# A change to a kernel

A Trainium2 kernel in raw Bass. Each change is traced through the code before it is run; then its result is given, and at the end why.

## The inputs

From the reference program:

~~~python
kernel_name = 'mk_gnn_resnorm_d1_gnn_r8_3e2c7a'
_drawn_inputs = setup_inputs
def setup_inputs(seed: int=0):
    np.random.seed(seed)
    _w = jnp.asarray
    def _rec_inputs():
        import jax
        import jax.numpy as jnp
        _gk = jax.random.key(seed)
        x = -0.000202 + 1 * jax.random.normal(jax.random.fold_in(_gk, 1), (12500, 128), jnp.float32)
        _s = jax.random.randint(jax.random.fold_in(_gk, 2), (200000,), 0, 12500, jnp.int32)
        _d = jax.random.randint(jax.random.fold_in(_gk, 3), (200000,), 0, 12500, jnp.int32)
        _loop = jnp.arange(12500, dtype=jnp.int32)
        src = jnp.concatenate([_s, _d, _loop])
        dst = jnp.concatenate([_d, _s, _loop])
        _o = jnp.argsort(dst, stable=True)
        src = src[_o]
        dst = dst[_o]
        return (x, src, dst)
    x, src, dst = _rec_inputs()
    def _L0_gnn_setup():
        import jax, jax.numpy as jnp
        import numpy as np
        N_NODES = 6250
        N_EDGES = 100000
        DIM = 128
        ATTN_DIM = 64
        key = jax.random.key(seed)
        ks = jax.random.split(key, 8)
        X = jax.random.normal(ks[0], (N_NODES, DIM), dtype=jnp.float32)
        edge_index = jax.random.randint(ks[1], (2, N_EDGES), 0, N_NODES, dtype=jnp.int64)
        s = 1.0 / np.sqrt(DIM)
        sa = 1.0 / np.sqrt(ATTN_DIM)
        Wq = jax.random.uniform(ks[2], (DIM, ATTN_DIM), jnp.float32, -s, s)
        Wk = jax.random.uniform(ks[3], (DIM, ATTN_DIM), jnp.float32, -s, s)
        Wphi = jax.random.uniform(ks[4], (ATTN_DIM,), jnp.float32, -sa, sa)
        Wy_w = jax.random.uniform(ks[5], (DIM, DIM), jnp.float32, -s, s)
        Wy_b = jax.random.uniform(ks[6], (DIM,), jnp.float32, -s, s)
        We = jax.random.uniform(ks[7], (ATTN_DIM, DIM), jnp.float32, -sa, sa)
        return {'X': X, 'edge_index': edge_index, 'Wq': Wq, 'Wk': Wk, 'Wphi': Wphi, 'Wy_w': Wy_w, 'Wy_b': Wy_b, 'We': We}
    _L0_gnn_all = _L0_gnn_setup()
    _L0_gnn_in = {k: v for k, v in _L0_gnn_all.items() if k in ('Wq', 'Wk', 'Wphi', 'Wy_w', 'Wy_b', 'We')}
    del _L0_gnn_all
    return {'x': x, 'src': src, 'dst': dst, 'L0_gnn_Wq': _L0_gnn_in['Wq'], 'L0_gnn_Wk': _L0_gnn_in['Wk'], 'L0_gnn_Wphi': _L0_gnn_in['Wphi'], 'L0_gnn_Wy_w': _L0_gnn_in['Wy_w'], 'L0_gnn_Wy_b': _L0_gnn_in['Wy_b'], 'L0_gnn_We': _L0_gnn_in['We']}
def setup_inputs(seed=0):
    import zlib
    import numpy as np
    out = dict(_drawn_inputs(seed))
    spreads = {}
    factors = {}
    for name, (base, spread) in spreads.items():
        noise = np.random.default_rng([zlib.crc32(name.encode()), seed]).standard_normal(out[name].shape)
        drawn = base * np.exp(spread * noise) if base else spread * noise
        out[name] = jnp.asarray(drawn.astype(out[name].dtype))
    for name, factor in factors.items():
        out[name] = (out[name] * factor).astype(out[name].dtype)
    return out
~~~

## The kernel

This version passes the check below. Parts that the changes do not touch are left out, as marked.

~~~python
import concourse.bass as bass
from concourse import mybir
from contextlib import ExitStack
PARTS = 128
COLS = 64
UNIT = 16
QUAD = 4
UNITS_PER_ROW = COLS // UNIT
CHUNK = 16
SORT_CHUNK = 28
QUADS_PER_CHUNK = CHUNK // QUAD
LOOSE_BOUND = 30.0
FAR = 65536.0
ENGINES = ("sync", "gpsimd", "vector", "scalar", "tensor")
class Line:
    def __init__(self, engine, sem):
        self.engine, self.sem, self.n = engine, sem, 0
    def after(self):
        if self.n:
            self.engine.wait_ge(self.sem, self.n)
    def did(self, made):
        made.then_inc(self.sem, 1)
        self.n += 1
def gnn_program(nc, x, src, dst, Wq, Wk, Wphi, Wy_w, Wy_b, We, out):
    f32, i32, u32 = mybir.dt.float32, mybir.dt.int32, mybir.dt.uint32
    bf16, f16 = mybir.dt.bfloat16, mybir.dt.float16
    ALU, ACT, AX = mybir.AluOpType, mybir.ActivationFunctionType, mybir.AxisListType
    N, D = x.shape
    E = src.shape[0]
    A = Wq.shape[1]
    NB = -(-N // PARTS)
    LAST = N - (NB - 1) * PARTS
    NT = -(-E // PARTS)
    EW = E // PARTS
    EREST = E - EW * PARTS
    ROW = A + D
    SUMS = D + A + 1
    SLOT = ROW + A + 1
    PB = 4
    assert PB * NB <= 512
    TPG = min(NT, (PARTS * COLS - NB * (UNIT - 1)) // PARTS // PB * PB)
    NG = -(-NT // TPG)
    g_tiles = [min(TPG, NT - g * TPG) for g in range(NG)]
    GAP = UNIT - 1 + PARTS - 1
    max_tiles = (E + NB * GAP) // PARTS
    NTS = -(-max_tiles // CHUNK) * CHUNK
    NQD = NTS // QUAD
    LIST = NTS * PARTS
    MAPC = 32
    assert NTS <= PARTS * MAPC and N + 1 < 1 << 14 and NB * (UNIT - 1) < PARTS * COLS // 2
    NBL = 8
    NBH = -(-NB // NBL)
    assert TPG * NBL <= 512
    GB = 4
    NE = NB + 1
    UPG = PARTS * UNITS_PER_ROW
    NQ = -(-NB // GB)
    XR = 4
    TX = 4
    MANY = 1 << 20
    NHC = -(-TPG // SORT_CHUNK)
    assert SORT_CHUNK % PB == 0
    QUADS = SORT_CHUNK // PB
    UNIT_BITS, TILE_BITS = UNIT.bit_length() - 1, PARTS.bit_length() - 1
    assert UNIT == 1 << UNIT_BITS and PARTS == 1 << TILE_BITS
    table = nc.dram_tensor("table", (N + 1, ROW), f32).ap()
    slist = nc.dram_tensor("sorted_list", (LIST + PARTS * COLS, 1), i32).ap()
    lolist = nc.dram_tensor("src_in_block_list", (NTS, PARTS), bf16).ap()
    ctx = ExitStack()
    def sb(where, name, shape, dt):
        return where.enter_context(nc.sbuf_tensor(name, shape, dt))
    def sem(name):
        return ctx.enter_context(nc.semaphore(name))
    with ctx:
        bank = [ctx.enter_context(nc.psum_tensor(f"bank{i}", [PARTS, 512], f32)) for i in range(8)]
# ... lines 76 to 79 left out
        before = sb(ctx, "before", [PARTS, PARTS], bf16)
# ... lines 81 to 88 left out
        BOUND, NSHIFT, RMAX, GMAX, EPS9, TMP = (stat[:, i:i + 1] for i in range(6))
        passes = sb(ctx, "passes", [1, 1], i32)
        used = sb(ctx, "tiles_used", [1, 1], i32)
        q3 = sb(ctx, "q_parts", [PARTS, NB * 3 * A], bf16)
# ... lines 93 to 95 left out
        def fence(e, name, n):
            e.drain().then_inc(fences[name], 1)
            for other in ENGINES:
                if other != name:
                    e.wait_ge(fences[other], n)
        def spread(col, n, m):
            return col.rearrange("p (a m) -> p a m", a=1).to_broadcast([PARTS, n, m])
# ... lines 103 to 125 left out
        ZU = max(z for z in range(1, 129) if LIST // PARTS % z == 0)
# ... lines 127 to 141 left out
        COUNT, TURNED = [bank[4], bank[5]], [bank[6], bank[7]]
        PLANS = [(n, g0, min(PB, NG - g0)) for n, g0 in enumerate(range(0, NG, PB))]
        TOTS, BASES = [bank[0], bank[1]], [bank[2], bank[3]]
        STEPS = NG + 7
# ... lines 146 to 148 left out
        def v3(ap, m):
            return ap[:, 0:m * NB].rearrange("p (g b) -> p g b", b=NB)
        def plans_at(j, lag):
            return [p_ for p_ in PLANS if p_[1] + p_[2] - 1 + 3 + lag == j]
        def q_split(i):
            b0 = i * GB
            n = min(GB, NB - b0)
            return b0, n, n if b0 + n < NB or LAST == PARTS else n - 1
        def x_loads(i):
            return 16 * sum((q_split(k)[2] > 0) + (q_split(k)[2] < q_split(k)[1]) for k in range(i % XR, i + 1, XR))
# ... lines 159 to 172 left out
        def gpsimd_early(e):
            e.iota(row1[:, :], [[1, PARTS]], base=1, channel_multiplier=0, allow_small_or_imprecise_dtypes=True).then_inc(iotas_made, 1)
            e.iota(part[:, :], [[0, 1]], base=1, channel_multiplier=1, allow_small_or_imprecise_dtypes=True).then_inc(iotas_made, 1)
            e.memset(zeros[:, :], 0).then_inc(zeros_made, 1)
            e.iota(rowt[:, :, :], [[1, max(NBH, NBL)], [0, TPG]], base=0, channel_multiplier=0,
                   allow_small_or_imprecise_dtypes=True).then_inc(rows_made, 1)
            e.iota(rowbc[:, :, :, :], [[0, QUADS], [1, NB], [0, PB]], base=0, channel_multiplier=0,
                   allow_small_or_imprecise_dtypes=True).then_inc(rows_made, 1)
            e.iota(row1s[:, :, :, :], [[0, QUADS], [1, PARTS], [0, PB]], base=1, channel_multiplier=0,
                   allow_small_or_imprecise_dtypes=True)
            e.iota(row1t[:, :, :, :], [[0, QUADS], [1, COLS], [0, PB]], base=1, channel_multiplier=0,
                   allow_small_or_imprecise_dtypes=True)
        ALL_EDGES = 16 * (4 if EREST else 2)
        def vector_early(e, line):
# ... lines 187 to 207 left out
            S_, D_ = srcs[:, :], dsts[:, :]
# ... lines 209 to 260 left out
        def scalar_early(e):
            def table_x(i):
                r0, r1 = N * i // TX, N * (i + 1) // TX
                e.dma_start(table[1 + r0:1 + r1, A:ROW], x[r0:r1, :]).then_inc(table_x_stored, 16)
            e.wait_ge(block_int, 1)
            e.activation(blk[:, :], tmp, ACT.Copy).then_inc(block_made, 1)
            e.wait_ge(high_int, 1)
            e.activation(blk_hi[:, :], high, ACT.Copy).then_inc(high_made, 1)
            e.wait_ge(edges_loaded, ALL_EDGES)
            e.activation(dsts[:, :], dsts[:, :], ACT.Copy, scale=256.0, bias=257.0).then_inc(dst_scaled, 1)
            e.wait_ge(rec_hi_int, 1)
            e.activation(rec_hi[:, :], tmp, ACT.Copy)
# ... lines 273 to 275 left out
            for i in range(STEPS):
                g = i - 3
                if 0 <= g < NG:
                    T = g_tiles[g]
# ... lines 280 to 285 left out
                if 0 <= g < NG:
                    T = g_tiles[g]
# ... lines 288 to 291 left out
                for n, g0, m in plans_at(i, 1):
                    e.wait_ge(totals_sum, n + 1)
                    if n >= 2:
                        e.wait_ge(starts_made, n - 1)
                    e.activation(toti[:, n % 2, 0:m, :], v3(TOTS[n % 2], m), ACT.Copy, bias=float(UNIT - 1)).then_inc(totals_out, 1)
                for n, g0, m in plans_at(i, 3):
                    e.wait_ge(base_split, n + 1)
# ... lines 299 to 308 left out
        def tensor_early(e):
            e.wait_ge(consts_made, 1)
            for i in range(STEPS):
                g = i - 3
                if 0 <= g < NG:
                    T = g_tiles[g]
# ... lines 315 to 322 left out
                if 0 <= g < NG:
                    T, C = g_tiles[g], COUNT[g % 2]
# ... lines 325 to 330 left out
                for n, g0, m in plans_at(i, 1):
# ... lines 332 to 334 left out
                    if n >= 2:
                        e.wait_ge(totals_out, n - 1)
                    e.matmul(TOTS[k][:, 0:m * NB], ones[0:TPG, :], flat_c, start=True, stop=True).then_inc(totals_sum, 1)
                    if n >= 2:
                        e.wait_ge(base_int_made, n - 1)
                    e.matmul(BASES[k][0:TPG, 0:m * NB], before[0:TPG, 0:TPG], flat_c, start=True, stop=True).then_inc(bases_sum, 1)
        early.close()
        plan = ExitStack()
# ... lines 343 to 362 left out
        COLB, TOTROW, TOT, BASE = bank[4], bank[5], bank[6], bank[7]
        GH = 512 // (2 * UNITS_PER_ROW)
        DEST = [bank[4]]
# ... lines 366 to 370 left out
        XSTEPS = NQ + XR + 2
        DEST_FROM = 8
        DPS = -(-NG // (XSTEPS - DEST_FROM))
        def dests_at(i):
            return [g for g in range((i - DEST_FROM) * DPS, (i - DEST_FROM + 1) * DPS) if i >= DEST_FROM and g < NG]
# ... lines 376 to 391 left out
        def gpsimd_plan(e):
            e.iota(unit_row[:, :], [[1, UPG]], base=0, channel_multiplier=0, allow_small_or_imprecise_dtypes=True).then_inc(numbers_made, 1)
            e.iota(unit_no[:, :], [[UNIT, UNITS_PER_ROW]], base=0, channel_multiplier=COLS,
                   allow_small_or_imprecise_dtypes=True).then_inc(numbers_made, 1)
            e.iota(tile_no[:, :], [[1, MAPC]], base=0, channel_multiplier=MAPC, allow_small_or_imprecise_dtypes=True).then_inc(numbers_made, 1)
        def scalar_plan(e):
            for i in range(XSTEPS):
                k = i - (XR - 1)
                if 0 <= k < NQ:
                    n = q_split(k)[1]
                    e.wait_ge(x_turned, k + 1)
                    if k >= 2:
                        e.wait_ge(kq_made, k - 1)
                    e.activation(xT[:, k % 2, 0:n * PARTS], bank[k % 2][:, 0:n * PARTS], ACT.Copy).then_inc(xT_made, 1)
                k = i - XR
                if 0 <= k < NQ:
# ... lines 408 to 426 left out
        def tensor_plan(e):
# ... lines 428 to 431 left out
            for i in range(XSTEPS):
# ... lines 433 to 453 left out
                if i == 5:
                    e.wait_ge(col_tiles_made, 1)
                    e.matmul(BASE[0:NB, 0:1], beforef[0:NB, 0:NB], colp[0:NB, 2:3], start=True, stop=True).then_inc(tiles_before, 1)
                    e.matmul(TOTROW[:, 0:NB], cupto[0:NB, NG - 1:NG].to_broadcast([NB, PARTS]), identf[0:NB, 0:NB], start=True, stop=True).then_inc(row_totals, 1)
                if i == 6:
                    e.wait_ge(deltas_made, 1)
                    e.matmul(TOT[0:NE, 0:NG], minus[0:NB, 0:NE], cdelta[0:NB], start=True, stop=True).then_inc(steps_sum, 1)
                if i == DEST_FROM:
                    e.wait_ge(step_parts, 1)
# ... lines 463 to 564 left out
        FLATS = 2
# ... lines 566 to 572 left out
        PL, OUTP = [bank[0], bank[1], bank[2], bank[3], bank[4], bank[7]], [bank[5], bank[6]]
# ... lines 574 to 577 left out
        def chunks_in(g):
            return -(-g_tiles[g] // SORT_CHUNK)
        def pieces(m):
            return [p_ for p_ in ((0, m // PB, PB), (m // PB, 1, m % PB)) if p_[1] and p_[2]]
        def quads_of(col, q, nq, w, n):
            if nq == 1:
                return col[:, q * PB:q * PB + w].rearrange("p (q a j) -> p q a j", q=1, a=1).to_broadcast([PARTS, 1, n, w])
            return col[:, q * PB:(q + nq) * PB].rearrange("p (q a j) -> p q a j", a=1, j=PB).to_broadcast([PARTS, nq, n, w])
        def chunk_no(g, c):
            return sum(chunks_in(k) for k in range(g)) + c
        def batches(g, c):
            end = min(g_tiles[g], (c + 1) * SORT_CHUNK)
            return [(t0, min(PB, end - t0)) for t0 in range(c * SORT_CHUNK, end, PB)]
# ... lines 591 to 621 left out
        def sync_sort(e):
            for g in range(NG):
                if g >= FLATS:
                    e.wait_ge(placed, batches_to[g - FLATS])
                for part_ in range(2):
                    e.dma_start(flat[part_:part_ + 1, g % FLATS, 0:g_tiles[g], :], base[0:g_tiles[g], part_, g, :]).then_inc(flat_loaded[g % FLATS], 16)
            for r in range(min(FLATS, NG)):
                e.wait_ge(flat_loaded[r], 32 * len(range(r, NG, FLATS)))
        def vector_sort(e, line):
            for what, g, c in sort_steps():
# ... lines 632 to 652 left out
                elif what == "place":
                    if g >= 2:
                        e.wait_ge(places_split, g - 1)
                    for t0, mt in batches(g, c):
                        b = batch_no[g, t0]
                        e.wait_ge(placed, b + 1)
                        e.tensor_reduce(pos[:, g % 2, t0:t0 + mt], PL[b % len(PL)][:, 0:mt * NB].rearrange("p (t b) -> p t b", b=NB),
                                        AX.X, ALU.max).then_inc(places_reduced, 1)
                elif what == "hot":
                    if g >= 2:
# ... lines 663 to 671 left out
                elif what == "split":
                    T = g_tiles[g]
# ... lines 674 to 699 left out
        def tensor_sort(e):
            for what, g, c in sort_steps():
                n = chunk_no(g, c)
                k = n % 2
                if what == "place":
# ... lines 705 to 707 left out
                    for t0, mt in batches(g, c):
                        b = batch_no[g, t0]
                        o = PL[b % len(PL)][:, 0:mt * NB]
                        if b >= len(PL):
                            e.wait_ge(places_reduced, b - len(PL) + 1)
                        h0 = t0 - c * SORT_CHUNK
                        e.matmul(o, ones[0:2, :], flat[:, g % FLATS, t0:t0 + mt, :], start=True, stop=False)
                        e.matmul(o, before_far[:, :], hot[:, g % 2, c, h0 // PB, :, 0:mt].rearrange("p b t -> p t b"), start=False, stop=True).then_inc(placed, 1)
                elif what == "add":
                    T, O = g_tiles[g], OUTP[g % 2]
# ... lines 718 to 724 left out
        def gpsimd_sort(e):
            for g in range(NG):
                e.wait_ge(group_merged, g + 1)
                if g:
                    e.wait_ge(units_moved, 16 * UNITS_PER_ROW * g)
                for j in range(UNITS_PER_ROW):
                    o = g * UNITS_PER_ROW + j
                    e.indirect_dma_start(slist, bass.IndirectOffsetOnAxis(ap=dest[:, o:o + 1].bitcast(u32), axis=0),
                                         sortd[:, g, j * UNIT:(j + 1) * UNIT], None).then_inc(units_moved, 16)
            e.wait_ge(units_moved, 16 * UNITS_PER_ROW * NG)
        late.close()
        sort.close()
        main = ExitStack()
        sums = sb(main, "block_sums", [PARTS, NB * SUMS], f32)
        lists = ExitStack()
        gidx = sb(lists, "dst_rows", [PARTS, NTS], i32)
        lo = sb(lists, "src_in_block", [PARTS, NTS], bf16)
        score = sb(lists, "scores", [PARTS, NTS], f32)
        RING, LOB = 5, 3
        slot = sb(lists, "gathered", [PARTS, RING, QUAD, SLOT], f32)
        oh = sb(lists, "src_onehots", [PARTS, 2, QUADS_PER_CHUNK, PARTS, QUAD], bf16)
        lob = sb(lists, "src_in_block_rows", [PARTS, LOB, CHUNK * PARTS], bf16)
        ohT = sb(lists, "src_onehots_T", [PARTS, 2, CHUNK * PARTS], bf16)
        ohw = sb(lists, "weighted_onehots", [PARTS, 3, QUAD, PARTS], f32)
        ephi = sb(lists, "e_times_phi", [PARTS, 2, QUAD, A], f32)
        wexp = sb(lists, "edge_weight", [PARTS, 3, QUAD], f32)
        row1c = sb(lists, "row_1_to_128_quad", [PARTS, PARTS, QUAD], bf16)
        part0 = sb(lists, "partition_number_from_0", [PARTS, 1], f32)
        rows_sb = sums[:, 0:-(-NTS // PARTS) * PARTS]
        lows_i = sums[:, -(-NTS // PARTS) * PARTS:2 * -(-NTS // PARTS) * PARTS].bitcast(i32)
        lows_b = sums[:, 2 * -(-NTS // PARTS) * PARTS:3 * -(-NTS // PARTS) * PARTS].bitcast(bf16)
        vi = score[:, :].bitcast(i32)
        NR = -(-NTS // PARTS)
        rw, rrest = NTS // PARTS, NTS % PARTS
        half = NR // 2 * PARTS
        LB = [bank[4], bank[5], bank[6], bank[7]]
        LOADS = list(range(0, NR, 4))
        rows_cleared, list_loaded = sem("rows_cleared"), sem("list_loaded")
# ... lines 763 to 765 left out
        def sync_lists(e):
            flat = slist[0:LIST, :].rearrange("(t a) u -> t (a u)", a=PARTS)
            if rrest:
                e.wait_ge(rows_cleared, 1)
                e.dma_start(rows_sb[0:rrest, rw * PARTS:NR * PARTS].bitcast(i32), flat[rw * PARTS:NTS, :]).then_inc(list_loaded, 16)
            if rw:
                e.dma_start(rows_sb[:, 0:rw * PARTS].rearrange("p (k e) -> p k e", e=PARTS).bitcast(i32),
                            flat[0:rw * PARTS, :].rearrange("(k p) e -> p k e", p=PARTS)).then_inc(list_loaded, 16)
            e.wait_ge(row0_stored, 16)
# ... lines 775 to 778 left out
            if rrest:
                e.dma_start(lolist[rw * PARTS:NTS, :], lv[0:rrest, rw, :]).then_inc(lows_stored, 16)
            e.wait_ge(lows_stored, LIST_DMAS)
        LIST_DMAS = 16 * ((rrest > 0) + (rw > 0))
        def list_width(i):
            return min(min(4, NR - i) * PARTS, NTS - i * PARTS)
        def vector_lists(e, line):
            if rrest:
                e.memset(rows_sb[:, rw * PARTS:NR * PARTS], 0.0).then_inc(rows_cleared, 1)
            e.wait_ge(list_loaded, LIST_DMAS)
            e.tensor_scalar(lows_i, rows_sb.bitcast(i32), 255, None, ALU.bitwise_and).then_inc(lows_masked, 1)
            e.wait_ge(lows_masked, 1)
            e.tensor_copy(rows_sb[:, half:], rows_sb[:, half:].bitcast(i32)).then_inc(rows_float_vector, 1)
            for n, i in enumerate(LOADS):
                if n % 2 == 0:
                    w = list_width(i)
                    e.wait_ge(list_turned, n + 1)
                    e.tensor_copy(vi[:, i * PARTS:i * PARTS + w], LB[n % 4][:, 0:w]).then_inc(list_out_vector, 1)
            e.wait_ge(list_out_vector, (len(LOADS) + 1) // 2)
            e.wait_ge(list_out_scalar, len(LOADS) // 2)
            line.did(e.tensor_scalar(gidx[:, :], vi, 8, None, ALU.logical_shift_right))
            line.after()
            e.tensor_scalar(vi, vi, 255, None, ALU.bitwise_and).then_inc(low_kept, 1)
            e.wait_ge(low_kept, 1)
            line.did(e.tensor_copy(lo[:, :], vi))
            line.did(e.tensor_scalar(part0[:, :], part[:, :], 0.0, None, ALU.add))
            line.did(e.memset(slot[:, :, :, SLOT - 1:SLOT], 1.0))
        def gpsimd_lists(e):
            e.iota(row1c[:, :, :], [[1, PARTS], [0, QUAD]], base=1, channel_multiplier=0, allow_small_or_imprecise_dtypes=True)
        def scalar_lists(e):
            e.wait_ge(list_loaded, LIST_DMAS)
            e.wait_ge(lows_masked, 1)
            if half:
                e.activation(rows_sb[:, 0:half], rows_sb[:, 0:half].bitcast(i32), ACT.Copy).then_inc(rows_float_scalar, 1)
            for n, i in enumerate(LOADS):
                if n % 2:
                    w = list_width(i)
                    e.wait_ge(list_turned, n + 1)
                    e.activation(vi[:, i * PARTS:i * PARTS + w], LB[n % 4][:, 0:w], ACT.Copy).then_inc(list_out_scalar, 1)
            e.activation(lows_b[:, 0:NR * PARTS], lows_i, ACT.Copy).then_inc(lows_made, 1)
            e.wait_ge(table_x_stored, 16 * TX)
        def tensor_lists(e):
# ... lines 821 to 823 left out
            for n, i in enumerate(LOADS):
                if n >= 4:
                    if n % 2:
                        e.wait_ge(list_out_scalar, n // 2 - 1)
                    else:
                        e.wait_ge(list_out_vector, n // 2 - 1)
                for j in range(min(4, NR - i)):
                    made = e.transpose(LB[n % 4][:, j * PARTS:(j + 1) * PARTS], rows_sb[:, (i + j) * PARTS:(i + j + 1) * PARTS], identf[:, :])
                made.then_inc(list_turned, 1)
        gathered = [sem(f"gathered_{i}") for i in range(RING)]
        lows_loaded = [sem(f"src_in_block_rows_loaded_{i}") for i in range(LOB)]
        sums_cleared_vector, sums_cleared_pool = sem("sums_cleared_vector"), sem("sums_cleared_pool")
        onehots_made, onehots_T_made = sem("src_onehots_made"), sem("src_onehots_T_made")
        queried, added_qk, tanh_made = sem("queried"), sem("added_qk"), sem("tanh_made")
        times_phi, scored, weights_made, weighted = sem("times_phi"), sem("scored"), sem("weights_made"), sem("weighted")
        totalled, accumulated = sem("totalled"), sem("accumulated")
        row_max, core_max, shift_made, eps_made = sem("row_max"), sem("core_max"), sem("shift_made"), sem("eps_made")
        steps_over = {k: sem(f"steps_over_{k}") for k in ENGINES}
        arrive = {k: sem(f"pass_over_{k}") for k in ENGINES if k != "sync"}
        leave = {k: sem(f"pass_next_{k}") for k in ENGINES if k != "sync"}
        pass_sems = [*gathered, *lows_loaded, sums_cleared_vector, sums_cleared_pool, onehots_made, onehots_T_made, queried, added_qk, tanh_made,
                     times_phi, scored, weights_made, weighted, totalled, accumulated, row_max, core_max, shift_made, eps_made, *steps_over.values()]
        QK, SM = [bank[0], bank[1]], [bank[4], bank[5], bank[6], bank[7]]
        H3 = NB * SUMS // 3
        NC = NTS // CHUNK
        SURE = min(NC, -(-NT // CHUNK))
        TAIL = 5
        def block_registers(e, name):
            return [e.alloc_register(f"{name}{i}") for i in range(CHUNK)]
        def load_blocks(e, regs, which, t):
            p_, c_ = t // MAPC, t % MAPC
            e.load(regs, bmap[p_:p_ + 1, which, c_:c_ + CHUNK])
        def in_parts(e, part_of_pass, used_tiles, landed):
            def more(c):
                end = c * QUADS_PER_CHUNK
                if c == NC:
                    part_of_pass(end, end + TAIL, end)
                    if landed:
                        landed(end)
                    return
                with e.If(used_tiles > c * CHUNK):
                    part_of_pass(end, end + QUADS_PER_CHUNK, end + QUADS_PER_CHUNK)
                    more(c + 1)
                with e.Else():
                    part_of_pass(end, end + TAIL, end)
                    if landed:
                        landed(end)
            part_of_pass(0, SURE * QUADS_PER_CHUNK, SURE * QUADS_PER_CHUNK)
            more(SURE)
        def sync_steps(e, first, end, limit):
            for q in range(first, min(end, limit), QUADS_PER_CHUNK):
                c = q // QUADS_PER_CHUNK
                if c >= LOB:
                    e.wait_ge(onehots_T_made, c - LOB + 1)
                e.dma_start(lob[:, c % LOB, :], lolist[c * CHUNK:(c + 1) * CHUNK, :].rearrange("(a t) e -> a (t e)", a=1)
                            .to_broadcast([PARTS, CHUNK * PARTS])).then_inc(lows_loaded[c % LOB], 16)
        def gpsimd_steps(e, first, end, limit):
            if first == 0:
                e.memset(sums[:, H3:2 * H3], 0.0).then_inc(sums_cleared_pool, 1)
            for q in range(first, min(end, limit)):
                r = q % RING
                if q >= RING:
                    e.wait_ge(totalled, q - RING + 1)
                for j in range(QUAD):
                    t = q * QUAD + j
                    e.indirect_dma_start(slot[:, r, j, 0:ROW], None, table,
                                         bass.IndirectOffsetOnAxis(ap=gidx[:, t:t + 1].bitcast(u32), axis=0)).then_inc(gathered[r], 16)
        def gpsimd_landed(e, end):
            for r in range(RING):
                uses = len(range(r, end, RING))
                if uses:
                    e.wait_ge(gathered[r], 16 * QUAD * uses)
        def tensor_steps(e, regs, first, end, limit):
            for step in range(first, end):
                q = step
                if q < limit:
                    c = q // QUADS_PER_CHUNK
                    if q % QUADS_PER_CHUNK == 0:
                        load_blocks(e, regs, 0, q * QUAD)
                    e.wait_ge(onehots_T_made, c + 1)
                    if q >= 2:
                        e.wait_ge(added_qk, q - 1)
                    for j in range(QUAD):
                        t = q * QUAD + j
                        o = t % CHUNK * PARTS
                        b = e.snap(regs[t % CHUNK], min_val=0, max_val=(NB - 1) * 3 * A)
                        for s_ in range(3):
                            made = e.matmul(QK[q % 2][:, j * A:(j + 1) * A], ohT[:, c % 2, o:o + PARTS], q3[:, bass.ds(b + s_ * A, A)],
                                            start=s_ == 0, stop=s_ == 2)
                    made.then_inc(queried, 1)
                q = step - 3
                if 0 <= q < limit:
                    r = q % RING
                    e.wait_ge(weighted, q + 1)
                    if q >= 2:
                        e.wait_ge(accumulated, (q - 1) * QUAD)
                    for j in range(QUAD):
                        o = j % 2 * SUMS
                        made = e.matmul(SM[q % 2 * 2 + j // 2][:, o:o + SUMS], ohw[:, q % 3, j, :], slot[:, r, j, A:SLOT], start=True, stop=True)
                    made.then_inc(totalled, 1)
        def scalar_steps(e, first, end, limit):
            for step in range(first, end):
                q = step - 1
                if 0 <= q < limit:
                    r = q % RING
                    e.wait_ge(added_qk, q + 1)
                    e.activation(slot[:, r, :, ROW:ROW + A], slot[:, r, :, ROW:ROW + A], ACT.Tanh).then_inc(tanh_made, 1)
                q = step - 2
                if 0 <= q < limit:
                    c = q // QUADS_PER_CHUNK
                    e.wait_ge(scored, q + 1)
                    e.activation(wexp[:, q % 3, :], score[:, q * QUAD:(q + 1) * QUAD], ACT.Exp, bias=NSHIFT).then_inc(weights_made, 1)
                    e.wait_ge(weights_made, q + 1)
                    e.wait_ge(onehots_made, c + 1)
                    if q >= 3:
                        e.wait_ge(totalled, q - 2)
                    for j in range(QUAD):
                        made = e.activation(ohw[:, q % 3, j, :], oh[:, c % 2, q % QUADS_PER_CHUNK, :, j], ACT.Copy, scale=wexp[:, q % 3, j:j + 1])
                    made.then_inc(weighted, 1)
        def vector_steps(e, regs, first, end, limit):
            if first == 0:
                e.memset(sums[:, 0:H3], 0.0).then_inc(sums_cleared_vector, 1)
                e.memset(sums[:, 2 * H3:NB * SUMS], 0.0).then_inc(sums_cleared_vector, 1)
                if SURE < NC:
                    e.memset(score[:, SURE * CHUNK:NTS], -1e30)
            for step in range(first, end):
                q = step
                if q < limit and q % QUADS_PER_CHUNK == 0:
                    c = q // QUADS_PER_CHUNK
                    e.wait_ge(lows_loaded[c % LOB], 16 * (c // LOB + 1))
                    if c >= 2:
                        e.wait_ge(queried, (c - 1) * QUADS_PER_CHUNK)
                    e.tensor_scalar(ohT[:, c % 2, :], lob[:, c % LOB, :], part0[:, :], None, ALU.is_equal).then_inc(onehots_T_made, 1)
                    if c >= 2:
                        e.wait_ge(weighted, (c - 1) * QUADS_PER_CHUNK)
                    e.tensor_tensor(oh[:, c % 2, :, :, :], lo[:, c * CHUNK:(c + 1) * CHUNK].rearrange("p (q a j) -> p q a j", a=1, j=QUAD)
                                    .to_broadcast([PARTS, QUADS_PER_CHUNK, PARTS, QUAD]),
                                    row1c[:, :, :].rearrange("p (a n) j -> p a n j", a=1).to_broadcast([PARTS, QUADS_PER_CHUNK, PARTS, QUAD]),
                                    ALU.is_equal).then_inc(onehots_made, 1)
                q = step - 1
                if 0 <= q < limit:
                    r = q % RING
                    e.wait_ge(queried, q + 1)
                    e.wait_ge(gathered[r], 16 * QUAD * (q // RING + 1))
                    e.tensor_tensor(slot[:, r, :, ROW:ROW + A], QK[q % 2][:, 0:QUAD * A].rearrange("p (j f) -> p j f", f=A), slot[:, r, :, 0:A],
                                    ALU.add).then_inc(added_qk, 1)
                q = step - 2
                if 0 <= q < limit:
                    r, k = q % RING, q % 2
                    e.wait_ge(tanh_made, q + 1)
                    if q >= 2:
                        e.wait_ge(scored, q - 1)
                    e.tensor_tensor(ephi[:, k], slot[:, r, :, ROW:ROW + A], spread(phi[:, :], QUAD, A), ALU.mult).then_inc(times_phi, 1)
                    e.wait_ge(times_phi, q + 1)
                    e.tensor_reduce(score[:, q * QUAD:(q + 1) * QUAD], ephi[:, k], AX.X, ALU.add).then_inc(scored, 1)
                q = step - 4
                if 0 <= q < limit:
                    if q % QUADS_PER_CHUNK == 0:
                        load_blocks(e, regs, 1, q * QUAD)
                    e.wait_ge(totalled, q + 1)
                    if q == 0:
                        e.wait_ge(sums_cleared_vector, 2)
                        e.wait_ge(sums_cleared_pool, 1)
                    for j in range(QUAD):
                        t = q * QUAD + j
                        o = j % 2 * SUMS
                        b = e.snap(regs[t % CHUNK], min_val=0, max_val=(NB - 1) * SUMS)
                        if t:
                            e.wait_ge(accumulated, t)
                        e.tensor_tensor(sums[:, bass.ds(b, SUMS)], sums[:, bass.ds(b, SUMS)], SM[q % 2 * 2 + j // 2][:, o:o + SUMS],
                                        ALU.add).then_inc(accumulated, 1)
        def over(e, name):
            e.drain().then_inc(steps_over[name], 1)
            for other in ENGINES:
                if other != name:
                    e.wait_ge(steps_over[other], 1)
        def next_pass(e, name):
            e.drain().then_inc(arrive[name], 1)
            e.wait_ge(leave[name], 1)
            e.sem_inc(leave[name], -1)
        def pass_count(e, name):
            reg = e.alloc_register(f"passes_{name}")
            e.reg_load(reg, passes[0:1, 0:1])
            used_reg = e.alloc_register(f"tiles_used_{name}")
            e.reg_load(used_reg, used[0:1, 0:1])
            return e.snap(reg, min_val=1, max_val=2), e.snap(used_reg, min_val=0, max_val=NTS)
        lists.close()
        fin = ExitStack()
        FB = 2
        FX, FR, FO = 4, 6, 3
# ... lines 1014 to 1020 left out
        fo = sb(fin, "out_rows", [PARTS, FO, FB, D], f32)
        sv = sums[:, :].rearrange("p (b s) -> p b s", s=SUMS)
        x_again = [sem(f"x_again_loaded_{i}") for i in range(FX)]
        out_stored = [sem(f"out_stored_{i}") for i in range(FO)]
# ... lines 1025 to 1027 left out
        TT, NUM = [bank[0], bank[1]], [bank[2], bank[3]]
        TE = A + 1
        NF = -(-NB // FB)
        FLAG = 7
        def f_split(i):
            b0 = i * FB
            n = min(FB, NB - b0)
            return b0, n, n if b0 + n < NB or LAST == PARTS else n - 1
        def f_dmas(i, ring):
            return 16 * sum((f_split(k)[2] > 0) + (f_split(k)[2] < f_split(k)[1]) for k in range(i % ring, i + 1, ring))
        def sync_final(e):
# ... lines 1039 to 1061 left out
            for r in range(min(FO, NF)):
                e.wait_ge(out_stored[r], f_dmas(max(i for i in range(r, NF, FO)), FO))
        def tensor_final(e):
            for step in range(NF + FLAG):
# ... lines 1066 to 1085 left out
        def scalar_final(e):
            for step in range(NF + FLAG):
# ... lines 1088 to 1097 left out
                if 0 <= i < NF:
# ... lines 1099 to 1101 left out
                    if i >= FR:
                        e.wait_ge(inverted, i - FR + 1)
                    e.activation(sd[:, r, 0, 0:n], mvar[:, r, 0:n, 1], ACT.Sqrt, bias=TMP).then_inc(deviations, 1)
                i = step - 7
                if 0 <= i < NF:
# ... lines 1107 to 1191 left out
        def _(e):
# ... lines 1193 to 1201 left out
            with e.Fori(0, rounds):
                in_parts(e, lambda first, end, limit: gpsimd_steps(e, first, end, limit), used_tiles, lambda end: gpsimd_landed(e, end))
                over(e, "gpsimd")
                e.wait_ge(row_max, 1)
                e.partition_all_reduce(GMAX, RMAX, PARTS, bass.bass_isa.ReduceOp.max).then_inc(core_max, 1)
                e.dma_reset()
                next_pass(e, "gpsimd")
        @block.vector
        def _(e):
# ... lines 1211 to 1218 left out
            fence(e, "vector", 4)
            rounds, used_tiles = pass_count(e, "vector")
            regs = block_registers(e, "vector_block")
            with e.Fori(0, rounds):
                in_parts(e, lambda first, end, limit: vector_steps(e, regs, first, end, limit), used_tiles, None)
                over(e, "vector")
                e.tensor_reduce(RMAX, score[:, :], AX.X, ALU.max).then_inc(row_max, 1)
                e.wait_ge(shift_made, 1)
                e.tensor_scalar(EPS9, TMP, 1e-9, None, ALU.mult)
                e.wait_ge(core_max, 1)
                e.tensor_scalar(NSHIFT, GMAX, -1.0, None, ALU.mult)
                next_pass(e, "vector")
            vector_final(e, line)
        @block.scalar
        def _(e):
# ... lines 1234 to 1242 left out
            with e.Fori(0, rounds):
                in_parts(e, lambda first, end, limit: scalar_steps(e, first, end, limit), used_tiles, None)
                over(e, "scalar")
                e.wait_ge(core_max, 1)
                e.activation(TMP, GMAX, ACT.Exp, bias=NSHIFT).then_inc(shift_made, 1)
                next_pass(e, "scalar")
            scalar_final(e)
# ... lines 1250 to 1268 left out
_INS = ["x", "src", "dst", "L0_gnn_Wq", "L0_gnn_Wk", "L0_gnn_Wphi", "L0_gnn_Wy_w", "L0_gnn_Wy_b", "L0_gnn_We"]
def kernel(**inputs):
# ... lines 1271 to 1275 left out
    for name in _INS:
        a = np.ascontiguousarray(inputs[name])
        arrays[f"in_{name}"] = a
        args.append(nc.dram_tensor(f"in_{name}", a.shape, mybir.dt.from_np(a.dtype), kind="ExternalInput").ap())
    shape = arrays["in_x"].shape
    args.append(nc.dram_tensor("out", shape, mybir.dt.float32, kind="ExternalOutput").ap())
# ... lines 1282 to 1285 left out
~~~

## The check

Each version is built for the chip and then run in the instruction-level simulator with its race detector on. The run must end, and the outputs must be finite and agree with the reference within bounds. A version can fail by a data race, a semaphore race, a deadlock, NaN or inf, wrong values, a read of memory that it has not written, or a refusal by the build. The simulator fills memory that was never written with NaN and refuses most reads of bytes that still belong to an earlier tile. The race detector takes semaphore waits and drains, with what follows from them, as order. Queue order serves between TensorE's matmuls and transposes, except in the row-tile case below; on another engine it does not order a compute instruction's write after an earlier compute instruction's read, whatever the distance. It also counts as data races, when nothing orders them, two engines on one PSUM bank and 32-partition quadrant, reads included; two matmuls from different row tiles of one tiling mode into one bank and quadrant; and two Pool instructions in which different Q7 cores both read or both write the same 16 partitions, the cores being counted from each operand's start partition. A wait on an engine's compute instruction covers its earlier compute instructions. Most reads of SBUF or PSUM bytes last written under another tensor's name are refused, padding included.

## Change 1, to the kernel above

~~~diff
--- before.py
+++ after.py
@@ -739,8 +739,11 @@
         lists = ExitStack()
         gidx = sb(lists, "dst_rows", [PARTS, NTS], i32)
         lo = sb(lists, "src_in_block", [PARTS, NTS], bf16)
-        score = sb(lists, "scores", [PARTS, NTS], f32)
-        RING, LOB = 5, 3
+        SCORES = 4
+        score = sb(lists, "scores", [PARTS, SCORES, QUAD], f32)
+        most = sb(lists, "highest_scores", [PARTS, QUAD], f32)
+        RING, LOB = 8, 3
+        assert RING * QUAD * SLOT >= NTS
         slot = sb(lists, "gathered", [PARTS, RING, QUAD, SLOT], f32)
         oh = sb(lists, "src_onehots", [PARTS, 2, QUADS_PER_CHUNK, PARTS, QUAD], bf16)
         lob = sb(lists, "src_in_block_rows", [PARTS, LOB, CHUNK * PARTS], bf16)
@@ -753,7 +756,7 @@
         rows_sb = sums[:, 0:-(-NTS // PARTS) * PARTS]
         lows_i = sums[:, -(-NTS // PARTS) * PARTS:2 * -(-NTS // PARTS) * PARTS].bitcast(i32)
         lows_b = sums[:, 2 * -(-NTS // PARTS) * PARTS:3 * -(-NTS // PARTS) * PARTS].bitcast(bf16)
-        vi = score[:, :].bitcast(i32)
+        vi = slot[:, :, :, :].rearrange("p r j f -> p (r j f)")[:, 0:NTS].bitcast(i32)
         NR = -(-NTS // PARTS)
         rw, rrest = NTS // PARTS, NTS % PARTS
         half = NR // 2 * PARTS
@@ -801,6 +804,7 @@
             e.tensor_scalar(vi, vi, 255, None, ALU.bitwise_and).then_inc(low_kept, 1)
             e.wait_ge(low_kept, 1)
             line.did(e.tensor_copy(lo[:, :], vi))
+            line.after()
             line.did(e.tensor_scalar(part0[:, :], part[:, :], 0.0, None, ALU.add))
             line.did(e.memset(slot[:, :, :, SLOT - 1:SLOT], 1.0))
         def gpsimd_lists(e):
@@ -836,18 +840,21 @@
         onehots_made, onehots_T_made = sem("src_onehots_made"), sem("src_onehots_T_made")
         queried, added_qk, tanh_made = sem("queried"), sem("added_qk"), sem("tanh_made")
         times_phi, scored, weights_made, weighted = sem("times_phi"), sem("scored"), sem("weights_made"), sem("weighted")
-        totalled, accumulated = sem("totalled"), sem("accumulated")
+        totalled, accumulated, highest_kept = sem("totalled"), sem("accumulated"), sem("highest_score_kept")
         row_max, core_max, shift_made, eps_made = sem("row_max"), sem("core_max"), sem("shift_made"), sem("eps_made")
         steps_over = {k: sem(f"steps_over_{k}") for k in ENGINES}
         arrive = {k: sem(f"pass_over_{k}") for k in ENGINES if k != "sync"}
         leave = {k: sem(f"pass_next_{k}") for k in ENGINES if k != "sync"}
         pass_sems = [*gathered, *lows_loaded, sums_cleared_vector, sums_cleared_pool, onehots_made, onehots_T_made, queried, added_qk, tanh_made,
-                     times_phi, scored, weights_made, weighted, totalled, accumulated, row_max, core_max, shift_made, eps_made, *steps_over.values()]
-        QK, SM = [bank[0], bank[1]], [bank[4], bank[5], bank[6], bank[7]]
+                     times_phi, scored, weights_made, weighted, totalled, accumulated, highest_kept, row_max, core_max, shift_made, eps_made, *steps_over.values()]
+        QKS, SMS = 4, 3
+        QK = [bank[i % 2][:, i // 2 * QUAD * A:(i // 2 + 1) * QUAD * A] for i in range(QKS)]
+        SM = [bank[2 + i] for i in range(2 * SMS)]
+        KEYS, SCORED, SUMMED, ADDED, ONEHOTS = 3, 4, 5, 6, 2
         H3 = NB * SUMS // 3
         NC = NTS // CHUNK
         SURE = min(NC, -(-NT // CHUNK))
-        TAIL = 5
+        TAIL = ADDED + 1
         def block_registers(e, name):
             return [e.alloc_register(f"{name}{i}") for i in range(CHUNK)]
         def load_blocks(e, regs, which, t):
@@ -901,38 +908,38 @@
                     if q % QUADS_PER_CHUNK == 0:
                         load_blocks(e, regs, 0, q * QUAD)
                     e.wait_ge(onehots_T_made, c + 1)
-                    if q >= 2:
-                        e.wait_ge(added_qk, q - 1)
+                    if q >= QKS:
+                        e.wait_ge(added_qk, q - QKS + 1)
                     for j in range(QUAD):
                         t = q * QUAD + j
                         o = t % CHUNK * PARTS
                         b = e.snap(regs[t % CHUNK], min_val=0, max_val=(NB - 1) * 3 * A)
                         for s_ in range(3):
-                            made = e.matmul(QK[q % 2][:, j * A:(j + 1) * A], ohT[:, c % 2, o:o + PARTS], q3[:, bass.ds(b + s_ * A, A)],
+                            made = e.matmul(QK[q % QKS][:, j * A:(j + 1) * A], ohT[:, c % 2, o:o + PARTS], q3[:, bass.ds(b + s_ * A, A)],
                                             start=s_ == 0, stop=s_ == 2)
                     made.then_inc(queried, 1)
-                q = step - 3
+                q = step - SUMMED
                 if 0 <= q < limit:
                     r = q % RING
                     e.wait_ge(weighted, q + 1)
-                    if q >= 2:
-                        e.wait_ge(accumulated, (q - 1) * QUAD)
+                    if q >= SMS:
+                        e.wait_ge(accumulated, (q - SMS + 1) * QUAD)
                     for j in range(QUAD):
                         o = j % 2 * SUMS
-                        made = e.matmul(SM[q % 2 * 2 + j // 2][:, o:o + SUMS], ohw[:, q % 3, j, :], slot[:, r, j, A:SLOT], start=True, stop=True)
+                        made = e.matmul(SM[q % SMS * 2 + j // 2][:, o:o + SUMS], ohw[:, q % 3, j, :], slot[:, r, j, A:SLOT], start=True, stop=True)
                     made.then_inc(totalled, 1)
         def scalar_steps(e, first, end, limit):
             for step in range(first, end):
-                q = step - 1
+                q = step - KEYS
                 if 0 <= q < limit:
                     r = q % RING
                     e.wait_ge(added_qk, q + 1)
                     e.activation(slot[:, r, :, ROW:ROW + A], slot[:, r, :, ROW:ROW + A], ACT.Tanh).then_inc(tanh_made, 1)
-                q = step - 2
+                q = step - SCORED
                 if 0 <= q < limit:
                     c = q // QUADS_PER_CHUNK
                     e.wait_ge(scored, q + 1)
-                    e.activation(wexp[:, q % 3, :], score[:, q * QUAD:(q + 1) * QUAD], ACT.Exp, bias=NSHIFT).then_inc(weights_made, 1)
+                    e.activation(wexp[:, q % 3, :], score[:, q % SCORES, :], ACT.Exp, bias=NSHIFT).then_inc(weights_made, 1)
                     e.wait_ge(weights_made, q + 1)
                     e.wait_ge(onehots_made, c + 1)
                     if q >= 3:
@@ -944,8 +951,7 @@
             if first == 0:
                 e.memset(sums[:, 0:H3], 0.0).then_inc(sums_cleared_vector, 1)
                 e.memset(sums[:, 2 * H3:NB * SUMS], 0.0).then_inc(sums_cleared_vector, 1)
-                if SURE < NC:
-                    e.memset(score[:, SURE * CHUNK:NTS], -1e30)
+                e.memset(most[:, :], -1e30).then_inc(sums_cleared_vector, 1)
             for step in range(first, end):
                 q = step
                 if q < limit and q % QUADS_PER_CHUNK == 0:
@@ -954,20 +960,39 @@
                     if c >= 2:
                         e.wait_ge(queried, (c - 1) * QUADS_PER_CHUNK)
                     e.tensor_scalar(ohT[:, c % 2, :], lob[:, c % LOB, :], part0[:, :], None, ALU.is_equal).then_inc(onehots_T_made, 1)
+                q = step - ONEHOTS
+                if 0 <= q < limit and q % QUADS_PER_CHUNK == 0:
+                    c = q // QUADS_PER_CHUNK
                     if c >= 2:
                         e.wait_ge(weighted, (c - 1) * QUADS_PER_CHUNK)
                     e.tensor_tensor(oh[:, c % 2, :, :, :], lo[:, c * CHUNK:(c + 1) * CHUNK].rearrange("p (q a j) -> p q a j", a=1, j=QUAD)
                                     .to_broadcast([PARTS, QUADS_PER_CHUNK, PARTS, QUAD]),
                                     row1c[:, :, :].rearrange("p (a n) j -> p a n j", a=1).to_broadcast([PARTS, QUADS_PER_CHUNK, PARTS, QUAD]),
                                     ALU.is_equal).then_inc(onehots_made, 1)
-                q = step - 1
+                q = step - KEYS
                 if 0 <= q < limit:
                     r = q % RING
                     e.wait_ge(queried, q + 1)
                     e.wait_ge(gathered[r], 16 * QUAD * (q // RING + 1))
-                    e.tensor_tensor(slot[:, r, :, ROW:ROW + A], QK[q % 2][:, 0:QUAD * A].rearrange("p (j f) -> p j f", f=A), slot[:, r, :, 0:A],
+                    e.tensor_tensor(slot[:, r, :, ROW:ROW + A], QK[q % QKS].rearrange("p (j f) -> p j f", f=A), slot[:, r, :, 0:A],
                                     ALU.add).then_inc(added_qk, 1)
-                q = step - 2
+                q = step - ADDED
+                if 0 <= q < limit:
+                    if q % QUADS_PER_CHUNK == 0:
+                        load_blocks(e, regs, 1, q * QUAD)
+                    e.wait_ge(totalled, q + 1)
+                    if q == 0:
+                        e.wait_ge(sums_cleared_vector, 3)
+                        e.wait_ge(sums_cleared_pool, 1)
+                    for j in range(QUAD):
+                        t = q * QUAD + j
+                        o = j % 2 * SUMS
+                        b = e.snap(regs[t % CHUNK], min_val=0, max_val=(NB - 1) * SUMS)
+                        if t:
+                            e.wait_ge(accumulated, t)
+                        e.tensor_tensor(sums[:, bass.ds(b, SUMS)], sums[:, bass.ds(b, SUMS)], SM[q % SMS * 2 + j // 2][:, o:o + SUMS],
+                                        ALU.add).then_inc(accumulated, 1)
+                q = step - SCORED
                 if 0 <= q < limit:
                     r, k = q % RING, q % 2
                     e.wait_ge(tanh_made, q + 1)
@@ -975,23 +1000,18 @@
                         e.wait_ge(scored, q - 1)
                     e.tensor_tensor(ephi[:, k], slot[:, r, :, ROW:ROW + A], spread(phi[:, :], QUAD, A), ALU.mult).then_inc(times_phi, 1)
                     e.wait_ge(times_phi, q + 1)
-                    e.tensor_reduce(score[:, q * QUAD:(q + 1) * QUAD], ephi[:, k], AX.X, ALU.add).then_inc(scored, 1)
-                q = step - 4
+                    if q >= SCORES:
+                        e.wait_ge(weights_made, q - SCORES + 1)
+                        e.wait_ge(highest_kept, q - SCORES + 1)
+                    e.tensor_reduce(score[:, q % SCORES, :], ephi[:, k], AX.X, ALU.add).then_inc(scored, 1)
+                q = step - SCORED - 1
                 if 0 <= q < limit:
-                    if q % QUADS_PER_CHUNK == 0:
-                        load_blocks(e, regs, 1, q * QUAD)
-                    e.wait_ge(totalled, q + 1)
-                    if q == 0:
-                        e.wait_ge(sums_cleared_vector, 2)
-                        e.wait_ge(sums_cleared_pool, 1)
-                    for j in range(QUAD):
-                        t = q * QUAD + j
-                        o = j % 2 * SUMS
-                        b = e.snap(regs[t % CHUNK], min_val=0, max_val=(NB - 1) * SUMS)
-                        if t:
-                            e.wait_ge(accumulated, t)
-                        e.tensor_tensor(sums[:, bass.ds(b, SUMS)], sums[:, bass.ds(b, SUMS)], SM[q % 2 * 2 + j // 2][:, o:o + SUMS],
-                                        ALU.add).then_inc(accumulated, 1)
+                    e.wait_ge(scored, q + 1)
+                    if q:
+                        e.wait_ge(highest_kept, q)
+                    else:
+                        e.wait_ge(sums_cleared_vector, 3)
+                    e.tensor_tensor(most[:, :], most[:, :], score[:, q % SCORES, :], ALU.max).then_inc(highest_kept, 1)
         def over(e, name):
             e.drain().then_inc(steps_over[name], 1)
             for other in ENGINES:
@@ -1222,7 +1242,7 @@
             with e.Fori(0, rounds):
                 in_parts(e, lambda first, end, limit: vector_steps(e, regs, first, end, limit), used_tiles, None)
                 over(e, "vector")
-                e.tensor_reduce(RMAX, score[:, :], AX.X, ALU.max).then_inc(row_max, 1)
+                e.tensor_reduce(RMAX, most[:, :], AX.X, ALU.max).then_inc(row_max, 1)
                 e.wait_ge(shift_made, 1)
                 e.tensor_scalar(EPS9, TMP, 1e-9, None, ALU.mult)
                 e.wait_ge(core_max, 1)
~~~

### Trace

1. Hunks in order.
 - `score` shrinks to [128, 4, 4], `most` [128, 4] is new, and RING goes from 5 to 8 for `slot` and `gathered`.
 - `vi` moves from `score` into the first NTS words of `slot`.
 - `line.after()` is added after the `lo` copy.
 - Semaphore `highest_kept` is added and put in `pass_sems`.
 - QK becomes four half-bank views of banks 0 and 1. SM becomes three pairs in banks 2 to 7. TAIL becomes 7.
 - Tensor, scalar and vector steps get lags KEYS 3, SCORED 4, SUMMED 5, ADDED 6 and ONEHOTS 2. The waits on `added_qk` and `accumulated` are loosened.
 - Vector gets a running maximum in `most`, the block sums move ahead of scoring, and RMAX reduces `most`.

2. Sizes. E = 412500, NB = 98, and max_tiles = (412500 + 98*142)//128 = 3331, so NTS = 3344. SLOT = 257. `slot` grows from 20560 to 32896 bytes per partition (+12336). `score` falls from 13376 to 64 and `most` adds 16. The net is 960 bytes less, so space is no concern. The assert holds: 8*4*257 = 8224 >= 3344. Four semaphores are added. The full count rests on lines left out, so it is not judged.

3. Does the `slot` memset hit `vi` while it is still read? `vi` covers words 0..3343, which include column 256 of thirteen gathered rows. Its reads are the `gidx` shift (followed by `line.after()`), the mask (`low_kept` waited) and the `lo` copy (the new `line.after()`). The scalar writes are covered by `list_out_scalar`. The memset of column 256 comes after all of them. The gathers come after a fence with drains, and they write only columns 0:192. Columns 192:256 are written by the add before tanh reads them. All bytes are written under the name `slot`. This closes.

4. Ring of 8. The gather for q = 8 waits `totalled` >= 1, so the matmuls that read slot 0 are done. The add and tanh of quad 0 precede its `weighted`, which those matmuls waited for. The add of quad 8 rewrites columns 192:256 after `gathered[0]` >= 128, which follows `totalled` >= 1. The product of quad 0 was waited through `times_phi`. `gpsimd_landed` loops over eight rings. Nothing is open here.

5. Deadlock by steps. At vector step 6 the sums of quad 0 wait `totalled` >= 1. Tensor step 5 supplies it after `weighted` >= 1 from scalar step 4, which needs `scored` >= 1 from vector step 4 and `onehots_made` >= 1 from vector step 2. Tanh of quad 0 is scalar step 3, after the vector add in step 3. Vector step 4c asks `queried` >= 4(c-1), made by tensor step 4c-5. At c = 2, vector step 10 asks `weighted` >= 4, made at scalar step 7. Every wait points to an earlier step. TAIL = 7 lets quad limit-1 reach its sum at step limit+5, inside end+7.

6. Score ring. For q = 4 the reduce into entry 0 waits `weights_made` >= 1 and `highest_kept` >= 1. Vector issued the latter at step 5 and is now at step 8. The maximum waits `scored` q+1 and `highest_kept` q. `most` is initialised by the third increment of `sums_cleared_vector`, and quad 0 waits for 3. The drain in `over` precedes the RMAX reduce. All operands are SBUF f32, which is legal.

7. Registers of the sum. Loads now happen at steps with q%4 == 0, that is step%4 == 2, while parts end at step%4 == 0. Quads 4c+2 and 4c+3 therefore run in the next part with the same allocated registers. They are snapped again there, before the next load. Both branches continue from the same values.

8. SM banks. Quad q uses banks 2+2(q%3) and the next one. For q = 3 tensor waits `accumulated` >= (3-3+1)*4 = 4, so all four reads of quad 0's pair are over. Quads 1 and 2 own other banks. Vector reads pair q only after `totalled` q+1. In the middle, q = 100 waits 392, which covers quads 0..97, and 97%3 = 100%3. This pair rotation is ordered.

9. QK banks. `QK = [bank[i % 2][:, i // 2 * QUAD * A:...]]` gives QK[0] = bank 0 columns 0..255, QK[1] = bank 1 columns 0..255, QK[2] = bank 0 columns 256..511, QK[3] = bank 1 columns 256..511. Bytes are disjoint, but quads q and q+2 share one bank on all four quadrants. The writer's only slot wait is now `if q >= QKS: e.wait_ge(added_qk, q - QKS + 1)`, which covers the reader of quad q-4. What orders the vector read of quad q-2 against the matmuls of quad q?

10. First trips. Tensor step 0 writes bank 0 and raises `queried` to 1. Step 1 writes bank 1. Step 2 waits only `onehots_T_made` >= 1 (already met) and writes bank 0 columns 256..511. Vector step 3 adds quad 0, reading bank 0 columns 0..255 after `queried` >= 1 and `gathered[0]` >= 64. The gathers of quad 0 wait for nothing from tensor. So neither does the add wait for quad 2's matmuls (it would need `queried` >= 3), nor do those matmuls wait for the add (they would need `added_qk` >= 1).

11. Indirect order, middle trip q = 10. Tensor waits `added_qk` >= 7 (quads 0..6). Through tensor step 9 it waited `weighted` >= 5 (quad 4). `onehots_T_made` >= 3 comes from vector step 8, behind the add of quad 4. None covers the add of quad 8, which reads bank 0 like quad 10. Vector at quad 8 asks `queried` >= 9, which does not cover quad 10. The last trips repeat this. The Trainium skill's PSUM page says that a TensorE write and a VectorE read on the same bank and quadrant collide even at disjoint columns. The old wait `added_qk >= q - 1` had covered this reader.

12. Bits in the shared bank. A `start` for quad 2 clears bits of bank 0, but quad 0's groups are complete by then, so values survive. No wrong number arises from the flags.

13. Weighing. List scratch, rings, score reuse, SM rotation and step order close. The half-bank QK views leave tensor writes of quad q unordered with the vector read of quad q-2, starting with quads 2 and 0. The missing order exists on every schedule and is met at the first steps of the main pass. The forecast is a data race as a PSUM bank conflict on bank 0.

Verdict before the run: it fails with a data race (chance of passing: 4 in 100).

### Result

The version failed with a data race.

~~~text
PsumBankConflict: PSUM bank conflict (core 0): PE WRITE(bank0) and the earlier DVE READ(bank0) both use PSUM bank 0, partitions 0-31, and nothing orders them: the earlier instruction is DVE instruction #2113 and engine PE is only synchronized with DVE instructions through #2111.
Prior Instruction I-17076 : DVE TensorTensor wait:S[gathered_0]>=64 out=[dt.float32@gathered_set+192:[[8224, 128], [257, 4], [1, 64]]] in=[dt.float32@bank0_set:[[512, 128], [1, 256]], dt.float32@gathered_set:[[8224, 128], [257, 4], [1, 64]]] op=AluOpType.add  update:S[added_qk]++1
Current Instruction I-85200 :  PE Matmult out=[dt.float32@bank0_set+256:[[512, 128], [1, 64]]] in=[dt.bfloat16@q_parts_set:R[PE_tmp_85198][[18816, 128], [1, 64]], dt.bfloat16@src_onehots_T_set+1024:[[4096, 128], [1, 128]]] start_tensor_calc=True stop_tensor_calc=False tile_size=(128, 128) tile_position=(0, 0) 
~~~

## Trying a fix

Step 10 found this fault. The DVE read waiting `gathered_0` >= 64 is quad 0's add from bank 0; the PE write at `bank0_set+256`, with `ohT` offset 1024 (tile 8), is quad 2. PE knows DVE only through #2111, not #2113. Whole banks for four QK slots supply the order.

~~~diff
--- before.py
+++ after.py
@@ -848,7 +848,7 @@
         pass_sems = [*gathered, *lows_loaded, sums_cleared_vector, sums_cleared_pool, onehots_made, onehots_T_made, queried, added_qk, tanh_made,
                      times_phi, scored, weights_made, weighted, totalled, accumulated, highest_kept, row_max, core_max, shift_made, eps_made, *steps_over.values()]
-        QKS, SMS = 4, 3
-        QK = [bank[i % 2][:, i // 2 * QUAD * A:(i // 2 + 1) * QUAD * A] for i in range(QKS)]
-        SM = [bank[2 + i] for i in range(2 * SMS)]
+        QKS, SMS = 4, 2
+        QK = [bank[i][:, 0:QUAD * A] for i in range(QKS)]
+        SM = [bank[QKS + i] for i in range(2 * SMS)]
         KEYS, SCORED, SUMMED, ADDED, ONEHOTS = 3, 4, 5, 6, 2
         H3 = NB * SUMS // 3
~~~

Each QK slot owns a bank, so `added_qk >= q - 3` covers the bank's last reader. SM has banks 4 to 7, and `accumulated >= (q - 1) * QUAD` covers quad q-2. That sum is vector step q+4, before tensor step q+5, so no cycle appears. The bank total is 4 + 4 = 8, and every lag stays. A fault later in the pass or in left-out lines remains possible, but the printed orders close, so passing is likely. Chance of passing: 88 in 100.

The patched version passed the check.

The patched version was not run on a chip. The patch cures the fault: each QK slot owns a whole bank, and the change's `added_qk` wait stays. It gives up the third SM pair: with `SMS` = 2 the tensor engine again waits for the sums of quad q-2, so the looser wait on `accumulated` is given up. Each SM bank also holds the columns of two tiles, but both belong to one quad, and the waits on `totalled` and `accumulated` cover both.

## Why change 1 failed

The rule is in the check and on the Trainium skill's PSUM page: a TensorE write and a VectorE read in one bank and quadrant collide even at disjoint columns, with an error and wrong read data. Before the change, `e.wait_ge(added_qk, q - 1)` covered the add of quad q-2, the last reader of the bank. A chip would be harmed whenever the two overlap in time (not run).

The trace in hindsight. The forecast before the run was right. Steps 9 and 10 decided it and named the very pair in the message. Step 11's count for quad 10 recounts correctly.

Step 5 is false in "Every wait points to an earlier step". Tanh of quad 0 in scalar step 3 waits for the add in vector step 3, and the exponential in scalar step 4 waits for `scored` from vector step 4, so some waits are met in the same-numbered step.

Step 3's fence before the gathers rests partly on left-out lines. The patched version keeps the score ring, the eight-slot ring and the step lags, which settles those doubts for the check. It replaces the three SM pairs of step 8 by two, so the rotation over three stays untested.

To carry over. When PSUM buffers are multiplied by splitting a bank into column views, check that the accesses of different engines to the whole bank and quadrant are ordered, one way or the other, not only those to the same columns. Here the writer's wait no longer covered the last reader of the bank, and nothing else ordered the two.
